# A change to a kernel

A Trainium2 kernel in raw Bass. Each change is traced through the code before it is run; then its result is given, and at the end why.

## The inputs

From the reference program:

~~~python
kernel_name = 'mk_adaln_d1_jaxref_r2_35e9e3'
~~~

The reference program's inputs, by name, type and shape:

~~~text
L0_attn_x: float32 [4, 2048, 512]
L0_attn_Wq: float32 [512, 512]
L0_attn_bq: float32 [512]
L0_attn_Wk: float32 [512, 512]
L0_attn_bk: float32 [512]
L0_attn_Wv: float32 [512, 512]
L0_attn_bv: float32 [512]
L0_attn_Wo: float32 [512, 512]
L0_attn_bo: float32 [512]
L0_ffn_weight: float32 [512, 512]
L0_ffn_bias: float32 [512]
L0_c: float32 [4, 512]
L0_wmod: float32 [512, 3072]
~~~

## The kernel

This version passes the check below. Parts that the changes do not touch are left out, as marked.

~~~python
from contextlib import ExitStack
import concourse.bass as bass
from concourse import mybir
def adaln_block(nc, x, wq, wk, wv, wo, wffn, wmod, c_t, bq_t, bk_t, bv_t, bo, bffn, out):
    f32 = mybir.dt.float32
    f32r = mybir.dt.float32r
    fp8 = mybir.dt.float8e4
    ALU = mybir.AluOpType
    ACT = mybir.ActivationFunctionType
    AX = mybir.AxisListType.X
    P = 128
    NB, S, D = x.shape
    KB = D // P
    TT = 4
    CT = TT * P
    CB = S // CT
    NCH = NB * CB
    BLK = 32
    NBLK = D // BLK
# ... lines 20 to 24 left out
    LN_EXP_SET = "natural_log_exp_and_others"
    GELU_SET = "gelu_apprx_tanh_and_others"
    K_, V_, Q_ = range(3)
# ... lines 28 to 37 left out
    with ctx:
        def sb(name, shape, dt=f32):
            return ctx.enter_context(nc.sbuf_tensor(name, shape, dt))
        def sem(name):
            return ctx.enter_context(nc.semaphore(name))
        w_hi = sb("w_hi", [P, 3, KB, D], f32r)
        w_lo = sb("w_lo", [P, 3, KB, D], f32r)
# ... lines 45 to 52 left out
        u_hi, u_lo = hu_hi[:, 1], hu_lo[:, 1]
        ek = sb("ek", [P, CT])
        eq = sb("eq", [P, CT])
        q_ring = sb("q_ring", [P, CB, KB, CT])
        ltb = sb("ltb", [P, 4, CT])
        lt = ltb[:, 0:2]
        tb = ltb[:, 2:4]
        xb = sb("xb", [P, 2, D])
        h2 = sb("h2", [P, 2, D])
        y8 = sb("y8", [P, 2, D], fp8)
        xd_hi = sb("xd_hi", [P, 2, KB, P], f32r)
        xd_lo = sb("xd_lo", [P, 2, KB, P], f32r)
        ysc = sb("ysc", [P, D])
        rows = sb("rows", [P, 5, D])
        ident = sb("ident", [P, P])
        sel = sb("sel", [64, P], f32r)
        bo_rows = sb("bo_rows", [64, D], f32r)
        sa_hl = sb("sa_hl", [P, KB, 2, NB], f32r)
# ... lines 71 to 90 left out
        na = sb("na", [P, KB])
# ... lines 92 to 95 left out
        amax = sb("amax", [P, TT, NBLK])
        s64 = sb("s64", [P, TT, NBLK])
        r64 = sb("r64", [P, TT, NBLK])
        qkv_ps = [ctx.enter_context(nc.psum_tensor(f"qkv_ps{i}", [P, CT], f32)) for i in range(3)]
        ta_ps = [ctx.enter_context(nc.psum_tensor(f"ta_ps{i}", [P, CT], f32)) for i in range(2)]
        tx_ps = ctx.enter_context(nc.psum_tensor("tx_ps", [P, CT], f32))
# ... lines 102 to 107 stand in the diff
        w_ld = [sem(f"w_ld{i}") for i in range(3)]
        wmod_ld = [sem(f"wmod_ld{i}") for i in range(6)]
        wffn_ld, bo_ld, bf_ld = sem("wffn_ld"), sem("bo_ld"), sem("bf_ld")
        xb_ld = [sem(f"xb_ld{i}") for i in range(2)]
        rows_st = sem("rows_st")
# ... lines 113 to 120 stand in the diff
        sta_ok = sem("sta_ok")
        rsa_ok = sem("rsa_ok")
        xn_ok = sem("xn_ok")
        ca_ok = sem("ca_ok")
        t_done = sem("t_done")
        hhi_ok, hlo_ok = sem("hhi_ok"), sem("hlo_ok")
        mm_done = sem("mm_done")
# ... lines 128 to 130 left out
        x_ok, ln_ok, r0_ok, t_ok, u_ok, uhi_ok = map(
            sem, ("x_ok", "ln_ok", "r0_ok", "t_ok", "u_ok", "uhi_ok"))
        gelu_ok, gg_ok = sem("gelu_ok"), sem("gg_ok")
        stb_ok = sem("stb_ok")
        rsb_ok = sem("rsb_ok")
        qn = sem("qn")
        xd_ok, x2b_ok, xhi_ok = map(sem, ("xd_ok", "x2b_ok", "xhi_ok"))
        START = 1
        r1_ok, ulo_ok, o_done, x2_ok, xt_done, xlo_ok, f_done, y_ok, fin_ok = from_start = [
            sem(s) for s in ("r1_ok", "ulo_ok", "o_done", "x2_ok", "xt_done", "xlo_ok", "f_done", "y_ok", "fin_ok")]
        block = ctx.enter_context(nc.Block())
        slot = lambda j: j & 1
        flat = "p k t -> p (k t)"
        passed = {e: sem(f"passed_{name}") for name, e in
                  (("sp", nc.sync), ("pool", nc.gpsimd), ("dve", nc.vector))}
        def wait_apart(eng, s, value):
            eng.wait_ge(s, value)
            eng.sem_inc(passed[eng], 1)
        @block.sync
        def _(sp):
            def load_xa(j):
                wait_apart(sp, t_done, KB * (j + 1))
                sp.dma_start(xa[:, :, :], x_v[(j + 1) & (NCH - 1)]).then_inc(xa_ld, 16)
            def load_xb(i, t):
                sp.wait_ge(x2_ok, START + (TT * i + t - 1 if t >= 2 else TT * i))
                sp.dma_start(xb[:, t % 2, :], x_v[i][:, t, :]).then_inc(xb_ld[t % 2], 16)
            def store(i, t, gs):
                sp.wait_ge(fin_ok, START + TT * i + t + 1)
                sp.dma_start(out_v[i][:, t, :], xg[:, gs, t, :]).then_inc(out_st[t], 16)
# ... lines 160 to 192 left out
            with nc.sync.Fori(1, NB) as n:
                load_rows(n - 1)
                with nc.sync.Fori(0, CB) as c:
                    j = n * CB + c
                    i = j - CB
                    load_xa(j)
                    for t in range(TT):
                        load_xb(i, t)
# ... lines 201 to 212 stand in the diff
                load_xb(i + 1, 3)
                store(i, 3, slot(i))
            for t in range(TT):
                store(NCH - 1, t, slot(NCH - 1))
            for t in range(TT):
                sp.wait_ge(out_st[t], 16 * (START + NCH))
        @block.tensor
        def _(pe):
            def product(psum, parts, start=True, stop=True):
                for m, (a, b) in enumerate(parts):
                    last = pe.matmul(psum, a, b, start=start and m == 0, stop=stop and m == len(parts) - 1)
# ... lines 224 to 226 left out
            def transpose_a(j, kb):
# ... lines 228 to 231 left out
                for t in range(TT):
                    last = pe.transpose(ta_ps[kb % 2][:, t * P:(t + 1) * P], xa[:, t, kb * P:(kb + 1) * P], ident[:, :])
                last.then_inc(t_done, 1)
            def qkv(j, fb, which, hs=0):
# ... lines 236 to 238 left out
                for kb in range(KB):
# ... lines 240 to 242 left out
                    last = product(qkv_ps[which][:, :], split3(w_hi[:, which, kb, f], w_lo[:, which, kb, f],
# ... lines 244 to 246 left out
            def attn_out(i, t, banks):
                if t == 0:
                    pe.wait_ge(uhi_ok, KB * (i + 1))
                    pe.wait_ge(ulo_ok, START + KB * (i + 1))
                k = slice(t * P, (t + 1) * P)
                product(banks[t][:, :],
                        [p for kb in range(KB) for p in split3(u_hi[:, kb, k], u_lo[:, kb, k],
                                                               wo_hi[:, kb, :], wo_lo[:, kb, :])]
                        + [(sel[:, :], bo_rows[:, :])]).then_inc(o_done, 1)
            def transpose_x(i, t):
                pe.wait_ge(xd_ok, TT * i + t + 1)
                pe.wait_ge(xlo_ok, START + TT * i + t)
                for kb in range(KB):
                    last = pe.transpose(tx_ps[:, kb * P:(kb + 1) * P], h2[:, t % 2, kb * P:(kb + 1) * P], ident[:, :])
                last.then_inc(xt_done, 1)
# ... lines 262 to 267 left out
            def mod_row(psum, wm):
                for kb in range(KB):
                    last = pe.matmul(psum[0:NB, :], st[:, kb, :], wm[:, kb, :], start=kb == 0, stop=kb == KB - 1)
                return last
            def row_to_columns(m):
                for ob in range(KB):
                    col = (m * KB + ob) * NB
                    last = pe.transpose(tx_ps[:, col:col + NB], h2[0:NB, m, ob * P:(ob + 1) * P], ident[0:NB, 0:NB])
                last.then_inc(col_ok, 1)
# ... lines 277 to 284 stand in the diff
            pe.wait_ge(silu_v, 3)
            pe.wait_ge(wmod_ld[1], 16)
            mod_row(o_ps[0], q_ring[:, 3]).then_inc(casa_ok, 1)
            pe.wait_ge(ident_ok, 2)
            transpose_a(0, 0)
            transpose_a(0, 1)
            pe.wait_ge(casa_cp, 1)
# ... lines 292 to 296 left out
            for fb in range(KB):
                for which in (K_, V_, Q_):
# ... lines 299 to 301 left out
                    if fb == KB - 1 and which == Q_:
                        transpose_a(1, 2)
                        transpose_a(1, 3)
                    qkv(0, fb, which)
                    if fb == 0 and which == K_:
                        pe.wait_ge(casa_cp, 2)
                        row_to_columns(1)
# ... lines 309 to 325 stand in the diff
            pe.wait_ge(row_cp, KB)
            for kb in range(KB):
                if kb == 3:
                    pe.wait_ge(wd_lo_ok, 1)
                for t in range(TT):
                    last = pe.transpose(WD_BANKS[kb][:, t * P:(t + 1) * P], g[:, t, kb * P:(kb + 1) * P], ident[:, :])
                last.then_inc(wd_t, 1)
# ... lines 333 to 347 left out
            with nc.tensor.Fori(1, NB) as n:
                with nc.tensor.Fori(0, CB) as c:
# ... lines 350 to 357 left out
                    def ffn_(t):
                        if t < 2:
                            pe.wait_ge(gelu_ok, TT * i + t + 3)
                        else:
                            pe.wait_ge(y_ok, START + TT * i + t - 1)
                        ffn(i, t)
                    for fb in range(2):
                        for which in (K_, V_, Q_):
                            qkv(j, fb, which)
# ... lines 367 to 378 stand in the diff
                    qkv(j, 3, Q_)
                    transpose_a(j + 1, 0)
                    transpose_a(j + 1, 1)
# ... lines 382 to 384 left out
                    transpose_a(j + 1, 3)
                    ffn_(3)
            pe.wait_ge(k_ok, KB * NCH)
# ... lines 388 to 411 stand in the diff
                act.wait_ge(t_done, KB * j + kb + 1)
                if kb == 0:
                    if free is not None:
                        act.wait_ge(mm_done, free)
                    act.wait_ge(ca_ok, j + 1)
                nc.scalar.activation(hu_hi[:, hs, kb, :], ta_ps[kb % 2][:, :], ACT.Identity,
                                     scale=ca_cur[:, kb:kb + 1]).then_inc(hhi_ok, 1)
            def exp_of(j, fb, which):
# ... lines 420 to 430 left out
                nc.scalar.activation(e[:, :], e[:, :], ACT.Identity, bias=1.0, scale=-1.0).then_inc(done, 1)
            def log_x(i, c, fb):
                act.wait_ge(x_ok, KB * i + fb + 1)
                act.wait_ge(r1_ok, START + (KB * i + fb - 1 if fb else KB * i))
                nc.scalar.activation(lt[:, fb % 2, :], q_ring[:, c, fb, :], ACT.Ln, bias=1.0).then_inc(ln_ok, 1)
# ... lines 436 to 447 stand in the diff
                act.wait_ge(out_st[t], 16 * (START + stored))
                nc.scalar.activation(xg[:, gs, t, :], bank[:, :], ACT.Gelu_apprx_tanh).then_inc(gelu_ok, 1)
            def xd_high(i, t):
                act.wait_ge(xt_done, START + TT * i + t + 1)
                act.wait_ge(f_done, START + (TT * i + t - 1 if t else TT * i))
                nc.scalar.activation(xd_hi[:, t % 2, :, :].rearrange(flat), tx_ps[:, :],
                                     ACT.Identity).then_inc(xhi_ok, 1)
# ... lines 455 to 486 left out
            with nc.scalar.Fori(1, NB) as n:
                act.wait_ge(bcur_ok, n + 1)
                with nc.scalar.Fori(0, CB) as c:
# ... lines 490 to 504 left out
                    exp_of(j, 1, K_)
                    u_high(i, 3, n - 1)
                    exp_of(j, 1, Q_)
                    nc.scalar.preload_act_table_set(GELU_SET)
                    for t in range(TT):
                        gelu(i, t, 1, o_ps[t % 2], i)
                    nc.scalar.preload_act_table_set(LN_EXP_SET)
# ... lines 512 to 519 stand in the diff
                    h_high(j + 1, 1)
# ... lines 521 to 531 stand in the diff
            for fb in range(2):
                first_recip(i, fb)
            u_high(i, 0, NB - 1)
            log_x(i, 0, 2)
            first_recip(i, 2)
            u_high(i, 1, NB - 1)
            log_x(i, 0, 3)
# ... lines 539 to 567 stand in the diff
                wait_apart(pool, sta_ok, 5 * (j + 1))
# ... lines 569 to 577 stand in the diff
                    pool.wait_ge(rows_ld, 16 * (n + 1))
                wait_apart(pool, gelu_ok, TT * i + t + 1)
                nc.gpsimd.tensor_tensor(xg[:, gs, t, :], xg[:, gs, t, :], rows[:, GA, :], ALU.mult).then_inc(gg_ok, 1)
            def rstd_b(i, t):
                s = TT * i + t
                wait_apart(pool, stb_ok, 2 * s + 2)
                nc.gpsimd.tensor_scalar(veb[:, t:t + 1], mvb[:, t, 1:2], LN_EPS, None, ALU.add).then_inc(rsb_ok, 1)
                pool.wait_ge(rsb_ok, 2 * s + 1)
                nc.gpsimd.tensor_tensor(rsb[:, t:t + 1], veb[:, t:t + 1], mhalf[:, 0:1], ALU.pow).then_inc(rsb_ok, 1)
            def dequant(i, t):
                s = TT * i + t
                wait_apart(pool, qn, 6 * s + 6)
                nc.gpsimd.tensor_tensor(h2[:, t % 2, :].rearrange("p (b e) -> p b e", e=BLK),
                                        y8[:, t % 2, :].rearrange("p (b e) -> p b e", e=BLK),
                                        s64[:, t, :].unsqueeze(2).to_broadcast([P, NBLK, BLK]),
                                        ALU.mult).then_inc(xd_ok, 1)
            def add_bias(i, t, gs):
                wait_apart(pool, qn, 6 * (TT * i + t) + 6)
                nc.gpsimd.tensor_tensor(xg[:, gs, t, :], xg[:, gs, t, :], rows[:, GBB, :], ALU.add).then_inc(x2b_ok, 1)
            def final(i, t, gs):
                s = TT * i + t
                pool.wait_ge(y_ok, START + s + 1)
                wait_apart(pool, x2b_ok, s + 1)
                nc.gpsimd.tensor_tensor(xg[:, gs, t, :], xg[:, gs, t, :], ysc[:, :], ALU.add).then_inc(fin_ok, 1)
# ... lines 602 to 611 left out
            rstd_a(0)
            rstd_a(1)
            with nc.gpsimd.Fori(1, CB) as j:
                rstd_a(j + 1)
            with nc.gpsimd.Fori(1, NB) as n:
                with nc.gpsimd.Fori(0, CB) as c:
                    j = n * CB + c
# ... lines 619 to 684 stand in the diff
                dve.wait_ge(xa_ld, 16 * (j + 1))
                for t in range(TT):
                    last = nc.vector.bn_stats(st6a[:, t, :], xa[:, t, :])
                last.then_inc(sta_ok, 1)
# ... lines 689 to 691 left out
            def norm_a(j):
                dve.wait_ge(rsa_ok, 2 * (j + 1))
                dve.wait_ge(sta_ok, 5 * (j + 1))
                for t in range(TT):
                    nc.vector.tensor_scalar(xa[:, t, :], xa[:, t, :], mva[:, t, 0:1], rsa[:, t:t + 1],
                                            ALU.subtract, ALU.mult).then_inc(xn_ok, 1)
# ... lines 698 to 701 left out
            def h_low(j, kb, hs=0):
                dve.wait_ge(hhi_ok, KB * j + kb + 1)
                nc.vector.scalar_tensor_tensor(out=hu_lo[:, hs, kb, :], in0=ta_ps[kb % 2][:, :], scalar=ca_cur[:, kb:kb + 1],
                                               in1=hu_hi[:, hs, kb, :].bitcast(f32), op0=ALU.mult,
                                               op1=ALU.subtract).then_inc(hlo_ok, 1)
            def k_of(j, fb, c):
                dve.wait_ge(ek_e, 3 * (KB * j + fb) + 3)
                nc.vector.scalar_tensor_tensor(out=ek[:, :], in0=qkv_ps[K_][:, :], scalar=b_cur[:, BK1, fb:fb + 1],
                                               in1=ek[:, :], op0=ALU.add, op1=ALU.max,
                                               accum_out=k_acc[:, fb, bass.ds(c, 1)]).then_inc(k_ok, 1)
            def v_of(j, fb, c):
                dve.wait_ge(mm_done, 3 * (KB * j + fb) + 2)
                dve.wait_ge(k_ok, KB * j + fb + 1)
                nc.vector.scalar_tensor_tensor(out=ek[:, :], in0=qkv_ps[V_][:, :], scalar=b_cur[:, BV, fb:fb + 1],
                                               in1=ek[:, :], op0=ALU.add, op1=ALU.mult,
                                               accum_out=kv_acc[:, fb, bass.ds(c, 1)]).then_inc(v_ok, 1)
            def q_of(j, fb, c, i=None):
                dve.wait_ge(eq_e, 3 * (KB * j + fb) + 3)
                if i is not None:
                    dve.wait_ge(u_ok, KB * i + fb + 1)
                nc.vector.scalar_tensor_tensor(out=q_ring[:, c, fb, :], in0=qkv_ps[Q_][:, :],
                                               scalar=b_cur[:, BQ1, fb:fb + 1], in1=eq[:, :],
                                               op0=ALU.add, op1=ALU.max).then_inc(q_ok, 1)
            def batch_sums(n):
# ... lines 726 to 736 left out
                nc.vector.scalar_tensor_tensor(out=na[:, :], in0=kv[:, :], scalar=-1.0, in1=rk[:, :],
                                               op0=ALU.mult, op1=ALU.mult).then_inc(kv_s, 1)
            def x_of(i, c, fb):
# ... lines 740 to 788 stand in the diff
                dve.wait_ge(xhi_ok, TT * i + t + 1)
                nc.vector.tensor_tensor(xd_lo[:, t % 2, :, :].rearrange(flat), tx_ps[:, :],
                                        xd_hi[:, t % 2, :, :].rearrange(flat).bitcast(f32),
                                        ALU.subtract).then_inc(xlo_ok, 1)
            def y_of(i, t):
                dve.wait_ge(f_done, START + TT * i + t + 1)
                dve.wait_ge(fin_ok, START + TT * i + t)
                nc.vector.tensor_tensor(ysc[:, :], o_ps[t % 2][:, :], rows[:, GB, :], ALU.mult).then_inc(y_ok, 1)
# ... lines 797 to 831 left out
            nc.vector.tensor_copy(h2[0:NB, 1, :], o_ps[1][0:NB, :]).then_inc(casa_cp, 1)
            h_low(0, 2)
            h_low(0, 3)
            w_low(1)
            dve.wait_ge(col_ok, 2)
            sa_ps = tx_ps[:, KB * NB:2 * KB * NB].rearrange("p (k n) -> p k n", n=NB)
            nc.vector.tensor_copy(sa_hl[:, :, 0, :], sa_ps).then_inc(sa_ok, 1)
# ... lines 839 to 847 stand in the diff
            dve.wait_ge(bias_cp, 3)
            for m, dst in ((K_, BK), (V_, BV), (Q_, BQ)):
                nc.vector.tensor_tensor(b_all[:, :, dst, :], sum_ps[:, m, 0], b_all[:, :, dst, :], ALU.add).then_inc(bias_cp, 1)
            dve.wait_ge(bias_cp, 6)
            for src, dst in ((BK, BK1), (BQ, BQ1)):
                nc.vector.tensor_scalar(b_all[:, :, dst, :], b_all[:, :, src, :], 1.0, None,
                                        ALU.add).then_inc(bias_cp, 1)
# ... lines 855 to 926 left out
            with nc.vector.Fori(1, NB) as n:
# ... lines 928 to 930 left out
                with nc.vector.Fori(0, CB) as c:
# ... lines 932 to 939 left out
                    newton(i, c, 2)
                    v_of(j, 0, c)
                    u_low(i, 1)
                    newton(i, c, 3)
                    q_of(j, 0, c, i)
                    u_low(i, 2)
# ... lines 946 to 980 stand in the diff
            dve.wait_ge(kv_s, 6 * NB)
            i = NCH - CB
            for fb in range(KB):
                x_of(i, 0, fb)
            newton(i, 0, 0)
            newton(i, 0, 1)
            u_low(i, 0)
            newton(i, 0, 2)
            u_low(i, 1)
            newton(i, 0, 3)
# ... lines 991 to 1036 stand in the diff
           L0_attn_bo, L0_ffn_weight, L0_ffn_bias, L0_c, L0_wmod):
    import numpy as np
    import concourse.bacc as bacc
    from concourse.bass_utils import run_bass_kernel_spmd
# ... lines 1041 to 1056 left out
~~~

## The check

Each version is built for the chip and then run in the instruction-level simulator with its race detector on. The run must end, and the outputs must be finite and agree with the reference within bounds. A version can fail by a data race, a semaphore race, a deadlock, NaN or inf, wrong values, a read of memory that it has not written, or a refusal by the build. The simulator fills memory that was never written with NaN and refuses most reads of bytes that still belong to an earlier tile. The race detector takes semaphore waits and drains, with what follows from them, as order. Queue order serves between TensorE's matmuls and transposes, except in the row-tile case below; on another engine it does not order a compute instruction's write after an earlier compute instruction's read, whatever the distance. It also counts as data races, when nothing orders them, two engines on one PSUM bank and 32-partition quadrant, reads included; two matmuls from different row tiles of one tiling mode into one bank and quadrant; and two Pool instructions in which different Q7 cores both read or both write the same 16 partitions, the cores being counted from each operand's start partition. A wait on an engine's compute instruction covers its earlier compute instructions. Most reads of SBUF or PSUM bytes last written under another tensor's name are refused, padding included.

## Change 1, to the kernel above

~~~diff
--- before.py
+++ after.py
@@ -102,6 +102,8 @@
         o_ps = [ctx.enter_context(nc.psum_tensor(f"o_ps{i}", [P, D], f32)) for i in range(2)]
         WD_BANKS = [tx_ps, *o_ps, tx_ps]
         OUT_BANKS = [*qkv_ps, ta_ps[0]]
+        SAW_BANKS = [*o_ps, tx_ps]
+        SAW_ROOM = (h2[:, 0], h2[:, 1], ysc)
         MOD_ROWS = (GA, GB, SB, CB1)
         MOD_ROOM = ((2, q_ring[:, 1]), (5, q_ring[:, 2]), (3, ltb), (4, q_ring[:, 1]))
         c_ld, braw_ld, xa_ld, wo_ld, rows_ld = map(sem, ("c_ld", "braw_ld", "xa_ld", "wo_ld", "rows_ld"))
@@ -113,8 +115,8 @@
         out_st = [sem(f"out_st{i}") for i in range(TT)]
         mhalf_ok, ident_ok, silu_e, silu_v, w_hi_ok, w_lo_ok = map(
             sem, ("mhalf_ok", "ident_ok", "silu_e", "silu_v", "w_hi_ok", "w_lo_ok"))
-        casa_ok, casa_cp, col_ok, ca1_ok, sa_ok, bias_ok, bias_cp, bcur_ok = map(
-            sem, ("casa_ok", "casa_cp", "col_ok", "ca1_ok", "sa_ok", "bias_ok", "bias_cp", "bcur_ok"))
+        casa_ok, casa_cp, col_ok, ca1_ok, sa_ok, saw_ok, saw_cp, bias_ok, bias_cp, bcur_ok = map(
+            sem, ("casa_ok", "casa_cp", "col_ok", "ca1_ok", "sa_ok", "saw_ok", "saw_cp", "bias_ok", "bias_cp", "bcur_ok"))
         row_ok, row_cp, row_st, rows_fin, wd_q, wd_t, wd_hi_ok, wd_lo_ok, wo_hi_ok, wo_lo_ok, bo_hi_ok, bo_lo_ok, sel_ok = map(
             sem, ("row_ok", "row_cp", "row_st", "rows_fin", "wd_q", "wd_t", "wd_hi_ok", "wd_lo_ok", "wo_hi_ok", "wo_lo_ok",
                   "bo_hi_ok", "bo_lo_ok", "sel_ok"))
@@ -201,12 +203,14 @@
                     for t in range(TT):
                         store(i, t, 1)
             load_rows(NB - 1)
-            for t in range(TT):
-                load_xb(NCH - CB, t)
+            load_xb(NCH - CB, 0)
+            load_xb(NCH - CB, 1)
+            load_xb(NCH - CB, 2)
+            load_xb(NCH - CB, 3)
             with nc.sync.Fori(NCH - CB, NCH - 1) as i:
                 load_xb(i + 1, 0)
+                store(i, 0, slot(i))
                 load_xb(i + 1, 1)
-                store(i, 0, slot(i))
                 store(i, 1, slot(i))
                 store(i, 2, slot(i))
                 load_xb(i + 1, 2)
@@ -277,8 +281,6 @@
             def late_row(m):
                 grp, room = MOD_ROOM[m]
                 pe.wait_ge(wmod_ld[grp], 16)
-                if m == 1:
-                    pe.wait_ge(bias_cp, 6)
                 if m >= 2:
                     pe.wait_ge(row_cp, m - 1)
                 mod_row(o_ps[m % 2], room).then_inc(row_ok, 1)
@@ -309,17 +311,23 @@
                 if fb == 0:
                     pe.wait_ge(sa_ok, 2)
                     for which in range(3):
+                        for kb in range(KB):
+                            pe.matmul(SAW_BANKS[which][0:2 * NB, :], sa_hl[:, kb].rearrange("p h n -> p (h n)"),
+                                      w_hi[:, which, kb, :], start=kb == 0, stop=False)
+                            last = pe.matmul(SAW_BANKS[which][0:NB, :], sa_hl[:, kb, 0, :], w_lo[:, which, kb, :],
+                                             start=False, stop=kb == KB - 1)
+                        last.then_inc(saw_ok, 1)
+                    for which in range(3):
+                        pe.wait_ge(saw_cp, which + 1)
                         for ob in range(KB):
-                            f = slice(ob * P, (ob + 1) * P)
                             col = (which * KB + ob) * 2 * NB
-                            for kb in range(KB):
-                                pe.matmul(o_ps[1][:, col:col + 2 * NB], w_hi[:, which, kb, f],
-                                          sa_hl[:, kb].rearrange("p h n -> p (h n)"), start=kb == 0, stop=False)
-                                last = pe.matmul(o_ps[1][:, col:col + NB], w_lo[:, which, kb, f], sa_hl[:, kb, 0, :],
-                                                 start=False, stop=kb == KB - 1)
+                            last = pe.transpose(ta_ps[0][:, col:col + 2 * NB],
+                                                SAW_ROOM[which][0:2 * NB, ob * P:(ob + 1) * P],
+                                                ident[0:2 * NB, 0:2 * NB])
                     last.then_inc(bias_ok, 1)
                 late_row(fb)
                 if fb == KB - 2:
+                    pe.wait_ge(bias_cp, 6)
                     transpose_a(1, 0)
                     transpose_a(1, 1)
             pe.wait_ge(wd_q, 5 * TT)
@@ -367,12 +375,12 @@
                     for t in range(TT):
                         attn(t)
                     qkv(j, 2, K_)
+                    transpose_x(i, 0)
                     qkv(j, 2, V_)
-                    transpose_x(i, 0)
                     qkv(j, 2, Q_)
-                    qkv(j, 3, K_)
                     transpose_x(i, 1)
                     ffn_(0)
+                    qkv(j, 3, K_)
                     ffn_(1)
                     transpose_x(i, 2)
                     qkv(j, 3, V_)
@@ -388,24 +396,36 @@
             pe.wait_ge(v_ok, KB * NCH)
             pe.wait_ge(q_ok, KB * NCH)
             pe.wait_ge(hlo_ok, KB * (NCH + 1))
-            for t in range(TT):
-                attn_out(NCH - CB, t, OUT_BANKS)
+            def out(i, t):
+                if not (isinstance(i, int) and i == NCH - CB):
+                    pe.wait_ge(gelu_ok, TT * (i - 1) + t + 1)
+                attn_out(i, t, OUT_BANKS)
             def back(i, t):
                 pe.wait_ge(y_ok, START + (TT * i + t - 1))
                 ffn(i, t)
+            out(NCH - CB, 0)
+            out(NCH - CB, 1)
+            transpose_x(NCH - CB, 0)
             with nc.tensor.Fori(NCH - CB, NCH - 1) as i:
-                for t in range(3):
-                    transpose_x(i, t)
-                    back(i, t)
+                out(i, 2)
+                back(i, 0)
+                out(i, 3)
+                transpose_x(i, 1)
+                back(i, 1)
+                transpose_x(i, 2)
+                back(i, 2)
+                out(i + 1, 0)
                 transpose_x(i, 3)
-                for t in range(TT):
-                    pe.wait_ge(gelu_ok, TT * i + t + 1)
-                    attn_out(i + 1, t, OUT_BANKS)
-                    if t == 0:
-                        back(i, 3)
-            for t in range(TT):
-                transpose_x(NCH - 1, t)
-                back(NCH - 1, t)
+                out(i + 1, 1)
+                back(i, 3)
+                transpose_x(i + 1, 0)
+            i = NCH - 1
+            out(i, 2)
+            back(i, 0)
+            out(i, 3)
+            for t in range(1, TT):
+                transpose_x(i, t)
+                back(i, t)
         @block.scalar
         def _(act):
             def h_high(j, kb, hs=0, free=None):
@@ -436,12 +456,13 @@
             def first_recip(i, fb):
                 act.wait_ge(ln_ok, KB * i + fb + 1)
                 nc.scalar.activation(lt[:, fb % 2, :], lt[:, fb % 2, :], ACT.Exp, scale=-1.0).then_inc(r0_ok, 1)
-            def u_high(i, fb, n):
+            def u_high(i, fb, n, u=None):
+                u = tb[:, fb % 2, :] if u is None else u
                 act.wait_ge(u_ok, KB * i + fb + 1)
                 if fb == 0:
                     act.wait_ge(o_done, START + TT * i)
                     act.wait_ge(kv_s, 6 * (n + 1))
-                nc.scalar.activation(u_hi[:, fb, :], tb[:, fb % 2, :], ACT.Identity,
+                nc.scalar.activation(u_hi[:, fb, :], u, ACT.Identity,
                                      scale=na[:, fb:fb + 1]).then_inc(uhi_ok, 1)
             def gelu(i, t, gs, bank, stored):
                 act.wait_ge(o_done, START + TT * i + t + 1)
@@ -512,8 +533,8 @@
                     exp_of(j, 2, K_)
                     xd_high(i, 0)
                     exp_of(j, 2, Q_)
+                    xd_high(i, 1)
                     exp_of(j, 3, K_)
-                    xd_high(i, 1)
                     xd_high(i, 2)
                     exp_of(j, 3, Q_)
                     h_high(j + 1, 0, 0, 3 * KB * (j + 1))
@@ -521,11 +542,8 @@
                     xd_high(i, 3)
                     h_high(j + 1, 2)
                     h_high(j + 1, 3)
-            def gelus(i):
-                nc.scalar.preload_act_table_set(GELU_SET)
-                for t in range(TT):
-                    gelu(i, t, slot(i), OUT_BANKS[t], i - 1)
-                nc.scalar.preload_act_table_set(LN_EXP_SET)
+            def gelu_(i, t):
+                gelu(i, t, slot(i), OUT_BANKS[t], i - 1)
             i = NCH - CB
             for fb in range(2):
                 log_x(i, 0, fb)
@@ -539,29 +557,38 @@
             first_recip(i, 3)
             u_high(i, 2, NB - 1)
             u_high(i, 3, NB - 1)
+            nc.scalar.preload_act_table_set(GELU_SET)
             act.wait_ge(t_done, KB * (NCH + 1))
-            gelus(i)
+            gelu_(i, 0)
+            gelu_(i, 1)
             with nc.scalar.Fori(0, CB - 1) as c:
                 i = c + (NCH - CB)
+                gelu_(i, 2)
+                xd_high(i, 0)
+                gelu_(i, 3)
+                nc.scalar.preload_act_table_set(LN_EXP_SET)
                 log_x(i + 1, c + 1, 0)
                 log_x(i + 1, c + 1, 1)
                 first_recip(i + 1, 0)
                 first_recip(i + 1, 1)
-                xd_high(i, 0)
-                u_high(i + 1, 0, NB - 1)
+                xd_high(i, 1)
                 log_x(i + 1, c + 1, 2)
+                log_x(i + 1, c + 1, 3)
                 first_recip(i + 1, 2)
-                xd_high(i, 1)
-                u_high(i + 1, 1, NB - 1)
-                log_x(i + 1, c + 1, 3)
                 first_recip(i + 1, 3)
-                u_high(i + 1, 2, NB - 1)
                 xd_high(i, 2)
-                u_high(i + 1, 3, NB - 1)
+                for fb in range(KB):
+                    u_high(i + 1, fb, NB - 1, q_ring[:, c + 1, fb, :])
+                nc.scalar.preload_act_table_set(GELU_SET)
+                gelu_(i + 1, 0)
                 xd_high(i, 3)
-                gelus(i + 1)
-            for t in range(TT):
-                xd_high(NCH - 1, t)
+                gelu_(i + 1, 1)
+            i = NCH - 1
+            gelu_(i, 2)
+            xd_high(i, 0)
+            gelu_(i, 3)
+            for t in range(1, TT):
+                xd_high(i, t)
         @block.gpsimd
         def _(pool):
             def rstd_a(j):
@@ -569,9 +596,10 @@
                 nc.gpsimd.tensor_scalar(vea[:, :], mva[:, :, 1], LN_EPS, None, ALU.add).then_inc(rsa_ok, 1)
                 pool.wait_ge(rsa_ok, 2 * j + 1)
                 nc.gpsimd.tensor_tensor(rsa[:, :], vea[:, :], mhalf[:, :], ALU.pow).then_inc(rsa_ok, 1)
-            def u_of(i, c, fb):
+            def u_of(i, c, fb, u=None):
+                u = tb[:, fb % 2, :] if u is None else u
                 wait_apart(pool, r1_ok, START + KB * i + fb + 1)
-                nc.gpsimd.tensor_tensor(tb[:, fb % 2, :], q_ring[:, c, fb, :], tb[:, fb % 2, :],
+                nc.gpsimd.tensor_tensor(u, q_ring[:, c, fb, :], tb[:, fb % 2, :],
                                         ALU.mult).then_inc(u_ok, 1)
             def gate(i, t, n, gs):
                 if t == 0:
@@ -619,66 +647,80 @@
                     i = j - CB
                     for fb in range(KB):
                         u_of(i, c, fb)
+                    rstd_a(j + 1)
                     gate(i, 0, n - 1, 1)
+                    gate(i, 1, n - 1, 1)
                     rstd_b(i, 0)
-                    gate(i, 1, n - 1, 1)
+                    gate(i, 2, n - 1, 1)
                     rstd_b(i, 1)
-                    gate(i, 2, n - 1, 1)
+                    gate(i, 3, n - 1, 1)
                     dequant(i, 0)
                     rstd_b(i, 2)
-                    gate(i, 3, n - 1, 1)
+                    add_bias(i, 0, 1)
                     dequant(i, 1)
-                    add_bias(i, 0, 1)
                     rstd_b(i, 3)
                     add_bias(i, 1, 1)
+                    final(i, 0, 1)
                     dequant(i, 2)
                     add_bias(i, 2, 1)
+                    final(i, 1, 1)
                     dequant(i, 3)
-                    final(i, 0, 1)
-                    rstd_a(j + 1)
                     add_bias(i, 3, 1)
-                    final(i, 1, 1)
                     final(i, 2, 1)
                     final(i, 3, 1)
             i = NCH - CB
             for fb in range(KB):
                 u_of(i, 0, fb)
-            def gates(i):
-                gate(i, 0, NB - 1, slot(i))
-                gate(i, 1, NB - 1, slot(i))
-                rstd_b(i, 0)
-                gate(i, 2, NB - 1, slot(i))
-                rstd_b(i, 1)
-                gate(i, 3, NB - 1, slot(i))
-                rstd_b(i, 2)
-                rstd_b(i, 3)
-            gates(i)
+            def gate_(i, t):
+                gate(i, t, NB - 1, slot(i))
+            gate_(i, 0)
+            gate_(i, 1)
+            rstd_b(i, 0)
+            dequant(i, 0)
+            rstd_b(i, 1)
             with nc.gpsimd.Fori(0, CB - 1) as c:
                 i = c + (NCH - CB)
                 gs = slot(i)
-                dequant(i, 0)
-                u_of(i + 1, c + 1, 0)
+                gate_(i, 2)
+                add_bias(i, 0, gs)
+                rstd_b(i, 2)
+                gate_(i, 3)
                 dequant(i, 1)
-                u_of(i + 1, c + 1, 1)
-                add_bias(i, 0, gs)
-                u_of(i + 1, c + 1, 2)
+                final(i, 0, gs)
+                rstd_b(i, 3)
+                add_bias(i, 1, gs)
                 dequant(i, 2)
-                u_of(i + 1, c + 1, 3)
-                add_bias(i, 1, gs)
-                dequant(i, 3)
-                final(i, 0, gs)
+                for fb in range(2):
+                    u_of(i + 1, c + 1, fb, q_ring[:, c + 1, fb, :])
                 add_bias(i, 2, gs)
                 final(i, 1, gs)
+                for fb in range(2, KB):
+                    u_of(i + 1, c + 1, fb, q_ring[:, c + 1, fb, :])
+                final(i, 2, gs)
+                dequant(i, 3)
+                gate_(i + 1, 0)
                 add_bias(i, 3, gs)
-                final(i, 2, gs)
+                rstd_b(i + 1, 0)
+                gate_(i + 1, 1)
+                dequant(i + 1, 0)
+                rstd_b(i + 1, 1)
                 final(i, 3, gs)
-                gates(i + 1)
             i, gs = NCH - 1, slot(NCH - 1)
-            for t in range(TT):
-                dequant(i, t)
-                add_bias(i, t, gs)
-            for t in range(TT):
-                final(i, t, gs)
+            gate_(i, 2)
+            add_bias(i, 0, gs)
+            rstd_b(i, 2)
+            gate_(i, 3)
+            dequant(i, 1)
+            final(i, 0, gs)
+            rstd_b(i, 3)
+            add_bias(i, 1, gs)
+            dequant(i, 2)
+            add_bias(i, 2, gs)
+            final(i, 1, gs)
+            dequant(i, 3)
+            add_bias(i, 3, gs)
+            final(i, 2, gs)
+            final(i, 3, gs)
         @block.vector
         def _(dve):
             def stats_a(j):
@@ -740,49 +782,63 @@
                 dve.wait_ge(q_ok, KB * i + fb + 1)
                 nc.vector.tensor_scalar(q_ring[:, c, fb, :], q_ring[:, c, fb, :], kse[:, fb:fb + 1], X_CAP,
                                         ALU.mult, ALU.min).then_inc(x_ok, 1)
+            def newton_a(i, c, fb, freed):
+                dve.wait_ge(r0_ok, KB * i + fb + 1)
+                dve.wait_ge(*freed)
+                nc.vector.scalar_tensor_tensor(out=tb[:, fb % 2, :], in0=q_ring[:, c, fb, :], scalar=1.0,
+                                               in1=lt[:, fb % 2, :], op0=ALU.add, op1=ALU.mult).then_inc(t_ok, 1)
+            def newton_b(i, fb):
+                dve.wait_ge(t_ok, KB * i + fb + 1)
+                nc.vector.scalar_tensor_tensor(out=tb[:, fb % 2, :], in0=tb[:, fb % 2, :], scalar=2.0,
+                                               in1=lt[:, fb % 2, :], op0=ALU.subtract, op1=ALU.mult).then_inc(r1_ok, 1)
             def newton(i, c, fb):
                 s = KB * i + fb
-                dve.wait_ge(r0_ok, s + 1)
-                dve.wait_ge(ulo_ok, START + (s - 1 if fb else s))
-                nc.vector.scalar_tensor_tensor(out=tb[:, fb % 2, :], in0=q_ring[:, c, fb, :], scalar=1.0,
-                                               in1=lt[:, fb % 2, :], op0=ALU.add, op1=ALU.mult).then_inc(t_ok, 1)
-                dve.wait_ge(t_ok, s + 1)
-                nc.vector.scalar_tensor_tensor(out=tb[:, fb % 2, :], in0=tb[:, fb % 2, :], scalar=2.0,
-                                               in1=lt[:, fb % 2, :], op0=ALU.subtract, op1=ALU.mult).then_inc(r1_ok, 1)
-            def u_low(i, fb):
+                newton_a(i, c, fb, (ulo_ok, START + (s - 1 if fb else s)))
+                newton_b(i, fb)
+            def u_low(i, fb, u=None):
+                u = tb[:, fb % 2, :] if u is None else u
                 dve.wait_ge(uhi_ok, KB * i + fb + 1)
-                nc.vector.scalar_tensor_tensor(out=u_lo[:, fb, :], in0=tb[:, fb % 2, :], scalar=na[:, fb:fb + 1],
+                nc.vector.scalar_tensor_tensor(out=u_lo[:, fb, :], in0=u, scalar=na[:, fb:fb + 1],
                                                in1=u_hi[:, fb, :].bitcast(f32), op0=ALU.mult,
                                                op1=ALU.subtract).then_inc(ulo_ok, 1)
-            def x2_of(i, t, gs):
-                s = TT * i + t
-                dve.wait_ge(gg_ok, s + 1)
+            def x2_add(i, t, gs=1):
+                dve.wait_ge(gg_ok, TT * i + t + 1)
                 dve.wait_ge(xb_ld[t % 2], 32 * i + 16 * (t // 2 + 1))
                 nc.vector.tensor_tensor(xg[:, gs, t, :], xg[:, gs, t, :], xb[:, t % 2, :], ALU.add).then_inc(x2_ok, 1)
-                wait_apart(dve, x2_ok, START + s + 1)
+            def x2_stats(i, t, gs=1):
+                wait_apart(dve, x2_ok, START + TT * i + t + 1)
                 nc.vector.bn_stats(st6b[:, t, :], xg[:, gs, t, :]).then_inc(stb_ok, 1)
-                wait_apart(dve, stb_ok, 2 * s + 1)
+            def x2_aggr(i, t):
+                wait_apart(dve, stb_ok, 2 * (TT * i + t) + 1)
                 nc.vector.bn_aggr(mvb[:, t, :], st6b[:, t, :]).then_inc(stb_ok, 1)
-            def quantise(i, t, gs):
+            def h_blocks(t):
+                return h2[:, t % 2, :].rearrange("p (b e) -> p b e", e=BLK)
+            def q_centre(i, t, gs=1):
                 s = TT * i + t
                 dve.wait_ge(stb_ok, 2 * s + 2)
                 dve.wait_ge(xt_done, START + (s - 1 if t else s))
                 nc.vector.scalar_tensor_tensor(out=h2[:, t % 2, :], in0=xg[:, gs, t, :], scalar=mvb[:, t, 0:1],
                                                in1=rows[:, CB1, :], op0=ALU.subtract, op1=ALU.mult).then_inc(qn, 1)
+            def q_adaln(i, t):
+                s = TT * i + t
                 dve.wait_ge(rsb_ok, 2 * s + 2)
                 dve.wait_ge(qn, 6 * s + 1)
                 nc.vector.scalar_tensor_tensor(out=h2[:, t % 2, :], in0=h2[:, t % 2, :], scalar=rsb[:, t:t + 1],
                                                in1=rows[:, SB, :], op0=ALU.mult, op1=ALU.add).then_inc(qn, 1)
-                dve.wait_ge(qn, 6 * s + 2)
-                hb = h2[:, t % 2, :].rearrange("p (b e) -> p b e", e=BLK)
-                nc.vector.tensor_reduce(amax[:, t, :], hb, AX, ALU.max, apply_absolute_value=True).then_inc(qn, 1)
-                dve.wait_ge(qn, 6 * s + 3)
+            def q_amax(i, t):
+                dve.wait_ge(qn, 6 * (TT * i + t) + 2)
+                nc.vector.tensor_reduce(amax[:, t, :], h_blocks(t), AX, ALU.max,
+                                        apply_absolute_value=True).then_inc(qn, 1)
+            def q_scale(i, t):
+                dve.wait_ge(qn, 6 * (TT * i + t) + 3)
                 nc.vector.tensor_scalar(s64[:, t, :], amax[:, t, :], AMAX_TO_S64, S64_MIN, ALU.mult,
                                         ALU.max).then_inc(qn, 1)
-                dve.wait_ge(qn, 6 * s + 4)
+            def q_recip(i, t):
+                dve.wait_ge(qn, 6 * (TT * i + t) + 4)
                 nc.vector.reciprocal(r64[:, t, :], s64[:, t, :]).then_inc(qn, 1)
-                wait_apart(dve, qn, 6 * s + 5)
-                nc.vector.tensor_tensor(y8[:, t % 2, :].rearrange("p (b e) -> p b e", e=BLK), hb,
+            def q_grid(i, t):
+                wait_apart(dve, qn, 6 * (TT * i + t) + 5)
+                nc.vector.tensor_tensor(y8[:, t % 2, :].rearrange("p (b e) -> p b e", e=BLK), h_blocks(t),
                                         r64[:, t, :].unsqueeze(2).to_broadcast([P, NBLK, BLK]), ALU.mult,
                                         saturate=False).then_inc(qn, 1)
             def xd_low(i, t):
@@ -839,9 +895,12 @@
             dve.wait_ge(sa_ok, 1)
             nc.vector.tensor_tensor(sa_hl[:, :, 1, :], sa_ps, sa_hl[:, :, 0, :].bitcast(f32), ALU.subtract).then_inc(sa_ok, 1)
             w_low(2)
+            for which in range(3):
+                dve.wait_ge(saw_ok, which + 1)
+                nc.vector.tensor_copy(SAW_ROOM[which][0:2 * NB, :], SAW_BANKS[which][0:2 * NB, :]).then_inc(saw_cp, 1)
             dve.wait_ge(bias_ok, 1)
             dve.wait_ge(braw_ld, 48)
-            sum_ps = o_ps[1][:, 0:3 * KB * 2 * NB].rearrange("p (w k h n) -> p w h n k", w=3, k=KB, h=2)
+            sum_ps = ta_ps[0][:, 0:3 * KB * 2 * NB].rearrange("p (w k h n) -> p w h n k", w=3, k=KB, h=2)
             for m, dst in ((K_, BK), (V_, BV), (Q_, BQ)):
                 nc.vector.tensor_tensor(b_all[:, :, dst, :], sum_ps[:, m, 1], b_raw[:, m, :].unsqueeze(1).to_broadcast([P, NB, KB]),
                                         ALU.add).then_inc(bias_cp, 1)
@@ -946,35 +1005,63 @@
                     k_of(j, 1, c)
                     u_low(i, 3)
                     v_of(j, 1, c)
-                    q_of(j, 1, c, i)
-                    dve.wait_ge(rows_ld, 16 * n)
-                    x2_of(i, 0, 1)
-                    x2_of(i, 1, 1)
-                    quantise(i, 0, 1)
-                    x2_of(i, 2, 1)
-                    quantise(i, 1, 1)
-                    k_of(j, 2, c)
-                    x2_of(i, 3, 1)
-                    v_of(j, 2, c)
-                    xd_low(i, 0)
-                    q_of(j, 2, c, i)
-                    quantise(i, 2, 1)
-                    k_of(j, 3, c)
-                    xd_low(i, 1)
-                    quantise(i, 3, 1)
-                    y_of(i, 0)
                     stats_a(j + 1)
                     ca_now(j + 1)
+                    q_of(j, 1, c, i)
+                    norm_a(j + 1)
+                    dve.wait_ge(rows_ld, 16 * n)
+                    x2_add(i, 0)
+                    x2_stats(i, 0)
+                    x2_aggr(i, 0)
+                    q_centre(i, 0)
+                    x2_add(i, 1)
+                    q_adaln(i, 0)
+                    x2_stats(i, 1)
+                    q_amax(i, 0)
+                    x2_aggr(i, 1)
+                    q_scale(i, 0)
+                    q_recip(i, 0)
+                    x2_add(i, 2)
+                    q_grid(i, 0)
+                    x2_stats(i, 2)
+                    q_centre(i, 1)
+                    x2_aggr(i, 2)
+                    k_of(j, 2, c)
+                    q_adaln(i, 1)
+                    x2_add(i, 3)
+                    q_amax(i, 1)
+                    x2_stats(i, 3)
+                    q_scale(i, 1)
+                    v_of(j, 2, c)
+                    q_recip(i, 1)
+                    xd_low(i, 0)
+                    q_grid(i, 1)
+                    x2_aggr(i, 3)
+                    q_centre(i, 2)
+                    q_of(j, 2, c, i)
+                    q_adaln(i, 2)
+                    xd_low(i, 1)
+                    q_amax(i, 2)
+                    y_of(i, 0)
+                    q_scale(i, 2)
+                    q_centre(i, 3)
+                    q_recip(i, 2)
+                    k_of(j, 3, c)
+                    q_grid(i, 2)
+                    q_adaln(i, 3)
                     y_of(i, 1)
+                    q_amax(i, 3)
+                    v_of(j, 3, c)
+                    q_scale(i, 3)
                     xd_low(i, 2)
-                    v_of(j, 3, c)
-                    norm_a(j + 1)
+                    q_recip(i, 3)
                     q_of(j, 3, c, i)
+                    q_grid(i, 3)
                     h_low(j + 1, 0)
                     h_low(j + 1, 1)
                     xd_low(i, 3)
+                    h_low(j + 1, 2)
                     y_of(i, 2)
-                    h_low(j + 1, 2)
                     h_low(j + 1, 3)
                     y_of(i, 3)
             batch_sums(NB - 1)
@@ -991,46 +1078,107 @@
             u_low(i, 2)
             u_low(i, 3)
             dve.wait_ge(rows_ld, 16 * NB)
-            for t in range(TT):
-                x2_of(i, t, slot(i))
+            def x2_whole(i, t):
+                x2_add(i, t, slot(i))
+                x2_stats(i, t, slot(i))
+                x2_aggr(i, t)
+            def quantise(i, t):
+                q_centre(i, t, slot(i))
+                q_adaln(i, t)
+                q_amax(i, t)
+                q_scale(i, t)
+                q_recip(i, t)
+                q_grid(i, t)
+            def newton_a_(m, c, fb):
+                newton_a(m, c, fb, (u_ok, KB * m + fb - 1) if fb >= 2 else (u_ok, KB * m))
+            x2_whole(i, 0)
+            quantise(i, 0)
+            x2_whole(i, 1)
             with nc.vector.Fori(0, CB - 1) as c:
                 i = c + (NCH - CB)
-                gs = slot(i)
-                quantise(i, 0, gs)
-                for fb in range(KB):
-                    x_of(i + 1, c + 1, fb)
-                newton(i + 1, c + 1, 0)
-                quantise(i, 1, gs)
-                newton(i + 1, c + 1, 1)
+                m, cm, gs = i + 1, c + 1, slot(i)
+                q_centre(i, 1, gs)
                 xd_low(i, 0)
-                u_low(i + 1, 0)
-                newton(i + 1, c + 1, 2)
+                x2_add(i, 2, gs)
+                q_adaln(i, 1)
+                x2_stats(i, 2, gs)
+                q_amax(i, 1)
+                x_of(m, cm, 0)
+                q_scale(i, 1)
+                x2_aggr(i, 2)
+                q_recip(i, 1)
+                x_of(m, cm, 1)
+                q_grid(i, 1)
+                x_of(m, cm, 2)
+                x_of(m, cm, 3)
+                y_of(i, 0)
+                q_centre(i, 2, gs)
+                x2_add(i, 3, gs)
+                q_adaln(i, 2)
+                x2_stats(i, 3, gs)
+                q_amax(i, 2)
                 xd_low(i, 1)
-                quantise(i, 2, gs)
-                y_of(i, 0)
-                u_low(i + 1, 1)
-                newton(i + 1, c + 1, 3)
-                u_low(i + 1, 2)
-                quantise(i, 3, gs)
+                q_scale(i, 2)
+                x2_aggr(i, 3)
+                q_recip(i, 2)
+                newton_a_(m, cm, 0)
+                q_grid(i, 2)
+                newton_b(m, 0)
+                newton_a_(m, cm, 1)
                 y_of(i, 1)
+                newton_b(m, 1)
+                q_centre(i, 3, gs)
+                newton_a_(m, cm, 2)
                 xd_low(i, 2)
-                u_low(i + 1, 3)
+                newton_b(m, 2)
+                newton_a_(m, cm, 3)
+                q_adaln(i, 3)
+                newton_b(m, 3)
+                u_low(m, 0, q_ring[:, cm, 0, :])
+                u_low(m, 1, q_ring[:, cm, 1, :])
+                q_amax(i, 3)
+                u_low(m, 2, q_ring[:, cm, 2, :])
+                q_scale(i, 3)
+                u_low(m, 3, q_ring[:, cm, 3, :])
+                q_recip(i, 3)
+                y_of(i, 2)
+                q_grid(i, 3)
+                x2_whole(m, 0)
                 xd_low(i, 3)
-                y_of(i, 2)
+                quantise(m, 0)
+                x2_whole(m, 1)
                 y_of(i, 3)
-                for t in range(TT):
-                    x2_of(i + 1, t, slot(i + 1))
             i, gs = NCH - 1, slot(NCH - 1)
-            quantise(i, 0, gs)
-            quantise(i, 1, gs)
+            q_centre(i, 1, gs)
             xd_low(i, 0)
-            quantise(i, 2, gs)
+            x2_add(i, 2, gs)
+            q_adaln(i, 1)
+            x2_stats(i, 2, gs)
+            q_amax(i, 1)
+            x2_aggr(i, 2)
+            q_scale(i, 1)
+            q_recip(i, 1)
+            q_grid(i, 1)
+            y_of(i, 0)
+            q_centre(i, 2, gs)
+            x2_add(i, 3, gs)
+            q_adaln(i, 2)
+            x2_stats(i, 3, gs)
+            q_amax(i, 2)
             xd_low(i, 1)
-            y_of(i, 0)
-            quantise(i, 3, gs)
+            q_scale(i, 2)
+            x2_aggr(i, 3)
+            q_recip(i, 2)
+            q_grid(i, 2)
+            q_centre(i, 3, gs)
             y_of(i, 1)
+            q_adaln(i, 3)
             xd_low(i, 2)
+            q_amax(i, 3)
+            q_scale(i, 3)
             y_of(i, 2)
+            q_recip(i, 3)
+            q_grid(i, 3)
             xd_low(i, 3)
             y_of(i, 3)
 def kernel(L0_attn_x, L0_attn_Wq, L0_attn_bq, L0_attn_Wk, L0_attn_bk, L0_attn_Wv, L0_attn_bv, L0_attn_Wo,
~~~

### Trace

1. The hunks, in order.
 - Setup: `SAW_BANKS` (o_ps[0], o_ps[1], tx_ps) and `SAW_ROOM` (h2[:,0], h2[:,1], ysc); new semaphores saw_ok and saw_cp.
 - SP: the tail's xb loads are written out, and store(i,0) moves ahead of load_xb(i+1,1).
 - PE prologue: the sa·W products become rows in three banks, then are transposed into ta_ps[0]; the bias_cp 6 wait moves.
 - PE main loop: transpose_x(i,0) and qkv(j,3,K_) move. PE tail is re-interleaved through `out` and `back`.
 - ACT: u_high takes an optional source; xd_high(i,1) moves; the tail's gelus are split.
 - Pool: u_of takes an optional destination; rstd_a moves early; gates, finals and dequants are reordered.
 - DVE: newton, x2 and quantise are split into single steps; copies of SAW_BANKS are added; main loop and tail are interleaved step by step.

2. Prologue banks. Does a SAW matmul hit a bank still being read? PE first passes `pe.wait_ge(sa_ok, 2)`; DVE's second sa_ok follows its reads of tx_ps, and PE passed casa_cp 2 before row_to_columns(1), so both o_ps banks are evacuated. The transposes into ta_ps[0] wait `saw_cp, which + 1`. DVE's copies stand after h_low(0,2) and h_low(0,3), each of which waits for its hhi_ok, so both readers of ta_ps[0] are finished.

3. Prologue rooms and operands. h2[0:NB] was last read by the PE transposes of row_to_columns; saw_ok comes from a later PE instruction, and a wait on it covers them. The copies fill [0:2*NB, 512], and the transposes read exactly [0:2*NB, 128 columns] of each with a 2NB×2NB identity, so no unwritten byte is read. Each SAW output is 512 fp32, one bank. Its group opens with start at kb 0 on rows 0:2NB, and the w_lo matmul adds on rows 0:NB in that quadrant; groups in the three banks do not clear each other. The column index `(which * KB + ob) * 2 * NB` agrees with the `(w k h n)` view.

4. The moved wait. late_row(0) writes o_ps[0] and late_row(1) writes o_ps[1]; the removed `if m == 1` wait protected the old sums in o_ps[1]. Those sums are now in ta_ps[0], and saw_cp 3 has been passed before late_row(0). ta_ps[0] is next written by transpose_a(1,0), behind `pe.wait_ge(bias_cp, 6)`, which covers all six reads of sum_ps.

5. Main loop, early norm. stats_a(j+1) waits xa_ld 16*(j+2); SP issues load_xa(j) first in its iteration, before any load_xb. Pool's rstd_a(j+1) follows only u_of 0..3, whose newtons are earlier on DVE. ca_now(j+1) overwrites ca_cur: k_of(j,0) has already waited through ACT and PE on qkv(j,...), which reads hu_lo after the last h_low(j); the body of ca_now is left out, but that chain stands in front of it.

6. x2 counters in the main loop. stb_ok takes two per s, stats then aggr. The order is stats 0, aggr 0, stats 1, aggr 1, stats 2, aggr 2, stats 3, aggr 3. The waits 2s+1 and 2s+2 therefore still name the right instructions. x2_ok goes 0, 1, 2, 3 in order.

7. qn in the main loop. It takes six per s: centre 1, adaln 2, amax 3, scale 4, recip 5, grid 6. Is the order kept across tiles? Tile 0 runs through q_grid(i,0) before q_centre(i,1); tile 1 through q_grid(i,1) before q_centre(i,2). For tile 2 the lines are:
 `q_amax(i, 2)`, `y_of(i, 0)`, `q_scale(i, 2)`, `q_centre(i, 3)`, `q_recip(i, 2)`, `k_of(j, 3, c)`, `q_grid(i, 2)`, `q_adaln(i, 3)`.
 Here tile 3's centre stands before tile 2's recip. Take i = 0, s = 2, base 12. Scale makes qn 16, q_centre(0,3) makes it 17, q_recip(0,2) 18, q_grid(0,2) 19, q_adaln(0,3) 20.

8. Consequence on Pool. dequant(0,2) does `wait_apart(pool, qn, 6 * s + 6)`, that is 18. The increment to 18 is q_recip's, not q_grid's. dequant then reads y8[:,0] and writes h2[:,0], while q_grid(0,2) writes y8[:,0] and reads h2[:,0]. Does another wait order them? Pool's previous instructions before dequant(i,2) are add_bias(i,1) (qn 12) and final(i,0) (y_ok of y_of(i,0)), both satisfied by DVE instructions ahead of q_scale(i,2). Nothing later than q_recip is awaited. The write of y8 and its read are unordered.

9. Consequence on DVE. q_grid(i,2) waits `qn, 6s + 5` = 17, which q_centre(i,3) meets. It reads r64[:,2], written by q_recip after that increment. The Trainium skill's Vector engine page says that the drain between two Vector instructions does not make a same-engine read-after-write safe. Between them k_of(j,3,c) waits ek_e; that comes from exp_of(j,3,K_) and PE's qkv(j,3,K_), which follow transpose_x(i,1) and ffn(i,0), none depending on q_recip(i,2). So r64 is a second unordered pair.

10. Is it a stall or a semaphore race instead? All qn increments are DVE's, in one program order, so which value each gives is definite. q_centre(i,3) needs xt_done START+4i+2, met by transpose_x(i,1), which needs only dequant(i,1) and xd_low(i,0), both ahead. v_of(j,3) needs transpose_x(i,2), hence dequant(i,2), whose 18 arrives. No cycle appears.

11. Tail. In the CB-1 loop, q_grid(i,1) precedes q_centre(i,2), q_grid(i,2) precedes q_centre(i,3), and q_grid(i,3) precedes quantise(m,0); the last chunk keeps this order too. x2_whole(m,0) and x2_whole(m,1) keep stb_ok alternating. SP's store(i,0) before load_xb(i+1,1) needs final(i,0), which needs only y_of(i,0), earlier than x2_whole(m,1). The in-place u in q_ring is read by u_high and u_low behind u_ok and uhi_ok.

12. Weighing. The prologue closes. The fault met first is in the first main-loop trip: the displaced q_centre(i,3) shifts qn by one, leaving y8, h2 and r64 accesses unordered on every schedule. Wrong values could follow from the same cause, but the race detector is expected to report first. The forecast is a data race between q_grid(i,2) and q_recip(i,2) or dequant(i,2).

Verdict before the run: it fails with a data race (chance of passing: 4 in 100).

### Result

The version failed with a data race.

~~~text
RaceCondition: Single-core race (core 0)
READ(h2) without proper synchronization with prior op WRITE(h2) which is Pool instruction #42, but this READ is only synchronized with Pool instructions through #37.
Prior Instruction I-2516 :  PL TensorTensor out=[dt.float32@h2_set:[[1024, 128], [1, 512]]] in=[dt.float8e4@y8_set:[[1024, 128], [1, 512]], dt.float32@s64_set+32:[[64, 128], [1, 16], [0, 32]]] op=AluOpType.mult  update:S[xd_ok]++1
Current Instruction I-3694 : DVE TensorTensor out=[dt.float8e4@y8_set:[[1024, 128], [1, 512]]] in=[dt.float32@h2_set:[[1024, 128], [1, 512]], dt.float32@r64_set+32:[[64, 128], [1, 16], [0, 32]]] op=AluOpType.mult  update:S[qn]++1
~~~

## Trying a fix

Steps 7 and 8 found this. Pool #42 is dequant(0,2), its s64+32 marking tile 2, released at qn 18 by q_recip; I-3694 is q_grid(0,2), reading h2 with only Pool #37 covered. The repair puts q_centre(i,3) after q_grid(i,2), so each tile's six increments stay together.

~~~diff
--- before.py
+++ after.py
@@ -1045,8 +1045,8 @@
                     y_of(i, 0)
                     q_scale(i, 2)
-                    q_centre(i, 3)
                     q_recip(i, 2)
                     k_of(j, 3, c)
                     q_grid(i, 2)
+                    q_centre(i, 3)
                     q_adaln(i, 3)
                     y_of(i, 1)
~~~

For tile 2, q_recip now gives 6s+5 and q_grid 6s+6, so q_grid waits for r64 and dequant waits for y8 and the h2 read. q_centre(i,3) still needs only transpose_x(i,1), whose inputs come earlier on DVE, so no cycle arises. Totals are unchanged and the tail loops already keep the six together. The remaining risk is a fault hidden in the prologue's successors or in the re-interleaved tail, which the first run did not reach. Chance of passing: 85 in 100.

The patched version passed the check.

The run confirms that with tile 3's centre behind tile 2's grid the version passes; it was not run on a chip. The patch cures the fault and gives up only that early centre; the other printed sequences keep a tile's six increments together. The forecast's "still needs only transpose_x(i,1), whose inputs come earlier on DVE" is false: `q_centre` also waits `stb_ok, 2 * s + 2`, and the transpose waits for Pool's `dequant(i, 1)`; both are met earlier.

## Why change 1 failed

The rule comes from the code: qn gives six increments per tile in the order centre, adaln, amax, scale, recip, grid, and the waits written as `6 * s` plus a step count on that order, on DVE and on Pool. In the passing kernel one `quantise` issued all six in a row, which kept the count.

A chip could be harmed too: the Trainium skill's architecture page says engines run in parallel and synchronise only through semaphores, so Pool may use stale y8 and destroy h2 early.

The trace in hindsight. The forecast was right. Steps 7 and 8 decided it: the recount of qn holds, and step 8 names the accesses of which the message reports one pair.

Step 11 is false in "needs only y_of(i,0)": `final` also waits `x2b_ok, s + 1`, and `dequant(i, 1)` stands ahead of it on Pool; both are met earlier, so its conclusion holds.

Step 9's r64 pair was not reported; the message names only the h2 pair. The Vector page that the step leans on also measures that one intervening DVE op removes stale reads, and `k_of(j, 3, c)` intervenes. The patched version has no such pair: recip gives 17, which `q_grid(i, 2)` awaits.

Step 5 leans partly on the left-out body of `ca_now`. Step 10's "needs only" leaves out what stands ahead of `transpose_x(i, 1)` on the tensor engine, such as `qkv(j, 2, Q_)`, whose waits are partly in left-out lines. The claim of no cycle, there and in the fix, leans on those lines too; the patched run ended.

To carry over. When a routine that counts on one semaphore is split and its steps are interleaved across tiles, list the increments in the new program order and check that each awaited value is still raised by the instruction meant, or by one ordered after it.
